# A change to a kernel

A Trainium2 kernel in Tile. Each change is traced through the code before it is run; then its result is given, and at the end why.

## The inputs

From the reference program:

~~~python
kernel_name = 'mk_gnn_resnorm_d2_gnn_r8_6a4e39'
~~~

The reference program's inputs, by name, type and shape:

~~~text
x: float32 [6250, 128]
src: int32 [100000]
dst: int32 [100000]
edge_attr_16: float32 [100000, 16]
L0_gnn_W_m1: float32 [96, 128]
L0_gnn_b_m1: float32 [96]
L0_gnn_W_m2: float32 [96, 128]
L0_gnn_b_m2: float32 [96]
L0_gnn_W_me: float32 [96, 16]
L0_gnn_b_me: float32 [96]
L0_gnn_W_net: float32 [96, 96]
L0_gnn_b_net: float32 [96]
L0_gnn_W_o1: float32 [128, 128]
L0_gnn_b_o1: float32 [128]
L0_gnn_W_o2: float32 [128, 96]
L0_gnn_b_o2: float32 [128]
L1_gnn_eW1: float32 [256, 128]
L1_gnn_eb1: float32 [128]
L1_gnn_eW2: float32 [128, 128]
L1_gnn_eb2: float32 [128]
L1_gnn_nW1: float32 [256, 128]
L1_gnn_nb1: float32 [128]
L1_gnn_nW2: float32 [128, 128]
L1_gnn_nb2: float32 [128]
~~~

## The kernel

This version passes the check below. Parts that the changes do not touch are left out, as marked.

~~~python
from contextlib import ExitStack
import concourse.bass as bass
import concourse.tile as tile
from concourse import mybir
from concourse.masks import make_identity
from concourse._compat import with_exitstack
FP = mybir.dt.float32
BF = mybir.dt.bfloat16
HF = mybir.dt.float16
I32 = mybir.dt.int32
AF = mybir.ActivationFunctionType
ALU = mybir.AluOpType
PE = mybir.EngineType.PE
DVE = mybir.EngineType.DVE
SP = mybir.EngineType.SP
PSUM = bass.MemoryType.PSUM
DRAM = bass.MemoryType.DRAM
MC = 96
RW = 128
BIG = float(1 << 22)
PADV = 200.0
FMAX = 3.4028234663852886e38
DONE = mybir.DependencyInfo(mybir.DependencyClass.Sync, mybir.DependencyReason.DATA)
WHY = "index below its bound by construction"
@with_exitstack
def gnn(ctx, tc, xr, xT, sdt, dfl, eat, wm12, bm12, bme, wme, wnet, wo1, wo2, bo1,
        ew1, eb1, ew2, eb2, nw1, nb1, nw2, nb2, out, parts=None, lead=0):
    nc = tc.nc
    N = out.shape[0]
    NB = xr.shape[0] // 128
    NC = NB + 1
    NT = sdt.shape[0]
    NSTEP = NT + NB - 1
    NSP = -(-NSTEP // 16) * 16
    NG = -(-NSP // 128)
# ... lines 36 to 38 left out
    const = ctx.enter_context(tc.tile_pool(name="const", bufs=1))
    dram = ctx.enter_context(tc.tile_pool(name="dram", bufs=1, space=DRAM))
    idf = const.tile([128, 128], FP)
    make_identity(nc, idf)
    idb = const.tile([128, 128], BF)
    nc.vector.tensor_copy(idb, idf)
    iof = const.tile([128, 128], FP)
    nc.gpsimd.iota(iof, [[1, 128]], base=0, channel_multiplier=0,
                   allow_small_or_imprecise_dtypes=True)
    iop = const.tile([128, 1], FP)
    nc.gpsimd.iota(iop, [[0, 1]], base=0, channel_multiplier=1,
                   allow_small_or_imprecise_dtypes=True)
    iob = const.tile([128, 128], BF)
    nc.vector.tensor_copy(iob, iof)
    ones = const.tile([128, 128], FP)
    nc.vector.memset(ones, 1.0)
    dlT = const.tile([128, NSP], FP)
    gix = const.tile([128, NSP], I32)
    jrow = const.tile([1, NSP], I32)
    eps = const.tile([128, 1], FP)
    nc.vector.memset(eps, 1e-5)
    first = ExitStack()
    l0 = first.enter_context(tc.tile_pool(name="l0", bufs=1))
    upto = ExitStack()
    l0d = upto.enter_context(tc.tile_pool(name="l0d", bufs=1, side="right"))
    trm = l0d.tile([128, 128], BF)
# ... lines 65 to 67 left out
    tri = l0d.tile([128, 128], FP)
    nc.vector.tensor_scalar(tri, trm, 1.0, None, op0=ALU.add)
    ioh = l0d.tile([128, 128, 16], BF)
    nc.vector.tensor_copy(ioh, iob.unsqueeze(2).to_broadcast([128, 128, 16]))
    iol = l0d.tile([128, NC, 16], BF)
    nc.vector.tensor_copy(iol, iob[:, :NC].unsqueeze(2).to_broadcast([128, NC, 16]))
    hib = l0d.tile([128, NSP], BF)
    lob = l0d.tile([128, NSP], BF)
    posA = l0d.tile([128, NSP], I32)
    msg1 = l0.tile([128, NB, 3, MC], BF)
    msg2 = l0d.tile([128, NB, 3, MC], BF)
    m1f = msg1.rearrange("p b h c -> p (b h c)")
    m2f = msg2.rearrange("p b h c -> p (b h c)")
    wea = l0d.tile([128, MC], BF)
    wnet_s = l0.tile([97, MC], FP)
    nc.sync.dma_start(wnet_s, wnet)
    d_hi = dram.tile([NSP, 128], BF, name="d_hi")
    d_dl = dram.tile([NSP, 128], BF, name="d_dl")
    d_ea = dram.tile([NSP, 3, 16 * 128], BF, name="d_ea")
    d_we = dram.tile([3, 16, MC], BF, name="d_we")
    d_j = dram.tile([NG, 128], I32, name="d_j")
    d_A = dram.tile([NB * 128, 128], FP, name="d_A")
    d_b = dram.tile([3, 2 * MC], BF, name="d_b")
    d_e = dram.tile([3, 128], BF, name="d_e")
    d_c = dram.tile([NB, 3, 128], BF, name="d_c")
    def split3(eng, out3, x, scr):
        nc.scalar.copy(out3(0), x)
        eng.tensor_tensor(scr, x, out3(0), ALU.subtract)
        nc.scalar.copy(out3(1), scr)
        eng.tensor_tensor(out3(2), scr, out3(1), ALU.subtract)
    K = len(parts)
    pinfo = []
    for pi, (s0, s1) in enumerate(parts):
        s1e = min(s1, NSTEP)
        NS = -(-(min(NT, s1e - s0) + NB) // 4) * 4
        low = NT - s0 if s1e == NSTEP else max(0, s1e - NB - s0 + 1)
        d_X = dram.tile([(NS + 1) * 128, RW], FP, name=f"d_X{pi}")
        d_G = dram.tile([NS * 128, RW], FP, name=f"d_G{pi}")
        C0 = l0d.tile([128, NC], FP, name=f"C0_{pi}")
        endc = const.tile([128, NB], I32, name=f"endc{pi}")
        bsr = l0.tile([1, NS], I32, name=f"bsr{pi}")
        pinfo.append((s0, s1, s1e, NS, low, d_X, d_G, C0, endc, bsr))
    fills = [[] for _ in parts]
    def hots(pool, u):
        oh = pool.tile([128, 128, 16], BF, name="ohh")
        nc.vector.tensor_tensor(
            oh, ioh, hib[:, u:u + 16].unsqueeze(1).to_broadcast([128, 128, 16]), ALU.is_equal)
        ol = pool.tile([128, NC, 16], BF, name="ohl")
        nc.vector.tensor_tensor(
            ol, iol, lob[:, u:u + 16].unsqueeze(1).to_broadcast([128, NC, 16]), ALU.is_equal)
        return oh, ol
    def prep(pi, p1, p2, ps, fill):
        s0, s1, s1e, NS, low, d_X, d_G, C0, endc, bsr = pinfo[pi]
        for t0 in range(low, NS + 1, 16):
            k = min(16, NS + 1 - t0)
# ... lines 123 to 127 left out
        hp = ps.tile([128, NC], FP, name="hp", bufs=1)
# ... lines 129 to 134 left out
        cnt = p1.tile([128, NC], FP, name="q_cnt")
        nc.vector.tensor_copy(cnt, hp)
        pr = ps.tile([128, 2, NC], FP, name="pr", bufs=1)
        nc.tensor.matmul(pr[:, 0, :], ones, cnt, start=True, stop=True)
        nc.tensor.matmul(pr[:, 1, :], tri, cnt, start=True, stop=True)
        tot = p1.tile([128, NB], FP, name="q_tot")
        nc.vector.tensor_copy(tot, pr[:, 0, :NB])
        tbi = p1.tile([128, NB], I32, name="q_tbi")
        nc.vector.tensor_copy(tbi, tot)
        nc.vector.tensor_scalar(tbi, tbi, 7, None, op0=ALU.arith_shift_right)
        tb = p1.tile([128, NB], FP, name="q_tb")
        nc.vector.tensor_scalar(tb, tbi, 1.0, None, op0=ALU.add)
        ts = p1.tile([128, NB], FP, name="q_ts")
        nc.vector.tensor_tensor_scan(ts, ones[:, :NB], tb, 0.0, op0=ALU.mult, op1=ALU.add)
        nc.vector.tensor_tensor(ts, ts, tb, ALU.subtract)
        ebf = p1.tile([1, NB], FP, name="q_ebf")
        nc.vector.scalar_tensor_tensor(ebf, ts[0:1], 128.0, tot[0:1], op0=ALU.mult, op1=ALU.add)
        pf = ps.tile([NB, 1], FP, name="sm")
        nc.tensor.matmul(pf, ebf, ones[0:1, 0:1], start=True, stop=True)
        fix = p1.tile([NB, 8], I32, name="q_fix")
        nc.vector.tensor_scalar(fix, iof[:NB, :8], 16.0, pf, op0=ALU.mult, op1=ALU.add)
        for i in range(8):
# ... lines 157 to 161 left out
            for o in fills[pi][:len(fills[pi]) - i]:
                tc.add_manual_dep(f.ins, o.ins.name, DONE, reason="the rest is filled first")
# ... lines 164 to 168 left out
        en = p1.tile([128, NB], FP, name="q_en")
        nc.vector.scalar_tensor_tensor(en, C0[:, :NB], -1.0, cnt[:, :NB],
                                       op0=ALU.add, op1=ALU.add)
        emp = p1.tile([128, NB], FP, name="q_emp")
        nc.vector.tensor_scalar(emp, cnt[:, :NB], 0.0, BIG, op0=ALU.is_equal, op1=ALU.mult)
        nc.vector.tensor_tensor(endc, en, emp, ALU.max)
        pb = ps.tile([NB, 1], FP, name="sm")
        nc.tensor.matmul(pb, ts[0:1], ones[0:1, 0:1], start=True, stop=True)
        tsc = p1.tile([NB, 1], FP, name="q_tsc")
        nc.vector.tensor_copy(tsc, pb)
        iot = p1.tile([NB, NS], FP, name="q_iot")
        nc.gpsimd.iota(iot, [[1, NS]], base=0, channel_multiplier=0,
                       allow_small_or_imprecise_dtypes=True)
        cmp = p1.tile([NB, NS], FP, name="q_cmp")
        nc.vector.tensor_scalar(cmp, iot, tsc, None, op0=ALU.is_ge)
        for n0 in range(0, NS, 512):
            n = min(512, NS - n0)
            pq = ps.tile([1, 512], FP, name="sm")
# ... lines 187 to 191 left out
    q1 = q1s.enter_context(tc.tile_pool(name="q1", bufs=1))
    fill = q1.tile([128, 16 * RW], FP, name="fill")
    nc.vector.memset(fill, PADV)
    ng0 = min(NG, -(-parts[0][1] // 128))
    tix = [q1.tile([128, 1], I32, name=f"tix{g}") for g in range(NG)]
    j128 = [q1.tile([128, 1], FP, name=f"j128_{g}") for g in range(NG)]
    def steps(g, p2, ps):
        n = min(128, NSP - g * 128)
        r = slice(g * 128, g * 128 + n)
        sd = p2.tile([128, 256], I32, name="sd")
# ... lines 202 to 204 left out
        dl = p2.tile([128, 128], FP, name="dl")
        nc.vector.tensor_scalar(dl[:n], sd[:n, 128:], j128[g][:n], None, op0=ALU.subtract)
        va = p2.tile([128, 128], FP, name="va")
# ... lines 208 to 210 left out
        sv = p2.tile([128, 128], FP, name="sv")
        nc.vector.scalar_tensor_tensor(sv[:n], sd[:n, :128], float(-NB * 128), va[:n],
                                       op0=ALU.add, op1=ALU.mult)
        svi = p2.tile([128, 3, 128], I32, name="svi")
# ... lines 215 to 217 left out
        rw = p2.tile([128, 3, 128], BF, name="rw")
# ... lines 219 to 222 left out
        pt = ps.tile([128, 3, 128], BF, name="pt")
        for k in range(3):
            nc.tensor.transpose(pt[:, k, :n], rw[:n, k], idb[:n, :n])
        nc.scalar.copy(hib[:, r], pt[:, 0, :n])
        nc.scalar.copy(lob[:, r], pt[:, 1, :n])
        nc.scalar.copy(dlT[:, r], pt[:, 2, :n])
        gx = p2.tile([128, 128], FP, name="gx")
        nc.vector.scalar_tensor_tensor(gx[:, :n], lob[:, r], 128.0, hib[:, r],
                                       op0=ALU.mult, op1=ALU.add)
        nc.vector.tensor_scalar(gix[:, r], gx[:, :n], float(NB * 128 - 1), None, op0=ALU.min)
    def features(g, p1, eng):
        n = min(128, NSP - g * 128)
        ei = p1.tile([128, 16 * 128], FP, name="ei")
# ... lines 236 to 239 left out
        for c in range(0, 2048 + 3 * 256, 256):
            if c < 2048:
                if c % 512 == 0:
                    eh = p1.tile([128, 3, 512], BF, name="eh", bufs=3)
                q[c] = (eh[:n, :, c % 512:c % 512 + 256],
                        p1.tile([128, 256], FP, name="es", bufs=4)[:n], eh)
                nc.scalar.copy(q[c][0][:, 0], ei[:n, c:c + 256])
            a = c - 256
            if a in q:
                nc.vector.tensor_tensor(q[a][1], ei[:n, a:a + 256], q[a][0][:, 0], ALU.subtract)
            a -= 256
            if a in q:
                nc.scalar.copy(q[a][0][:, 1], q[a][1])
            a -= 256
            if a in q:
# ... lines 255 to 258 left out
    with ExitStack() as c2:
        p0 = c2.enter_context(tc.tile_pool(name="p0", bufs=1))
        fl = p0.tile([128, 2, NT], I32)
        ab = p0.tile([128, 2, NT], FP)
        ss = p0.tile([128, NT], FP)
        ww = p0.tile([128, NT], FP)
        scr = p0.tile([128, NT], FP)
        jcl = p0.tile([128, NG], I32)
        sidx = p0.tile([128, NG], FP)
        nc.gpsimd.iota(sidx, [[128, NG]], base=0, channel_multiplier=1,
                       allow_small_or_imprecise_dtypes=True)
        def where(c0, c1, gs):
# ... lines 271 to 288 left out
            for g in gs:
                tj = p0.tile([128, 2], FP, name="tj", bufs=2)
# ... lines 291 to 296 left out
                jc = p0.tile([128, 1], FP, name="jc", bufs=2)
# ... lines 298 to 301 left out
        p1 = c2.enter_context(tc.tile_pool(name="pa", bufs=1))
        p2 = c2.enter_context(tc.tile_pool(name="pb", bufs=2))
        ps = c2.enter_context(tc.tile_pool(name="ps_p", bufs=2, space=PSUM))
        for g in range(ng0):
            steps(g, p2, ps)
        def rest():
            we = p1.tile([16, MC], FP, name="we")
            nc.sync.dma_start(we, wme)
            weh = p1.tile([16, 3, MC], BF, name="weh")
            wes = p1.tile([16, MC], FP, name="wes")
# ... lines 312 to 315 left out
            wm_s = p1.tile([128, 2 * MC], FP, name="wm_s")
            nc.sync.dma_start(wm_s, wm12)
            bm_s = p1.tile([1, 2 * MC], FP, name="bm_s")
            nc.sync.dma_start(bm_s, bm12.unsqueeze(0))
            be_s = p1.tile([1, MC], FP, name="be_s")
            nc.sync.dma_start(be_s, bme.unsqueeze(0))
            nc.gpsimd.tensor_tensor(bm_s[:, :MC], bm_s[:, :MC], be_s, ALU.add)
            b3 = p1.tile([1, 3, 2 * MC], BF, name="b3")
            bs = p1.tile([1, 2 * MC], FP, name="bs")
            split3(nc.gpsimd, lambda i: b3[:, i], bm_s, bs)
            nc.sync.dma_start(d_b, b3)
            bm3 = p1.tile([3, 2 * MC], BF, name="bm3")
            nc.sync.dma_start(bm3, d_b)
            on3 = p1.tile([3, 128], BF, name="on3")
# ... lines 330 to 332 left out
            for b0 in range(0, NB, 4):
                nb = min(4, NB - b0)
                xt = p1.tile([128, 512], FP, name="xt", bufs=10)
                nc.sync.dma_start(xt[:, :nb * 128], xT[:, b0 * 128:(b0 + nb) * 128])
                xts.append(xt)
            for b0 in range(0, NB, 4):
                nb = min(4, NB - b0)
                xt = xts[b0 // 4]
                ms = p1.tile([128, 2, 4, MC], FP, name="ms", bufs=3)
                for k in range(0, nb, 2):
                    nk = min(2, nb - k)
                    pm = ps.tile([128, 2, 2 * MC], FP, name="pm")
# ... lines 345 to 348 left out
                    for t, m in ((1, msg2), (0, msg1)):
                        b = slice(b0 + k, b0 + k + nk)
                        x = pm[:, :nk, t * MC:(t + 1) * MC]
                        nc.scalar.copy(m[:, b, 0, :], x)
                        nc.vector.tensor_tensor(ms[:, t, k:k + nk], x, m[:, b, 0, :],
                                                ALU.subtract)
                yield
                for t, m in ((1, msg2), (0, msg1)):
                    b = slice(b0, b0 + nb)
                    nc.scalar.copy(m[:, b, 1, :], ms[:, t, :nb])
                    e = nc.vector if t else nc.gpsimd
                    e.tensor_tensor(m[:, b, 2, :], ms[:, t, :nb], m[:, b, 1, :], ALU.subtract)
# ... lines 361 to 371 left out
    def split_c(pool, C):
        hi = pool.tile([128, NC], BF, name="Chi")
        nc.vector.tensor_copy(hi, C)
        lo = pool.tile([128, NC], HF, name="Clo")
        nc.vector.tensor_tensor(lo, C, hi, ALU.subtract)
        return hi, lo
    def slots(pi, ld, oh, w, cw, hc, psn, psh):
        s0, s1, s1e, NS, low, d_X, d_G, C0, endc, bsr = pinfo[pi]
        n = -(-(s1e - s0) // 4)
        G = [dict() for _ in range(n)]
        rows, ohs = {}, {}
        def load(u):
            if u < s1e:
                nu = min(16, s1e - u)
                rows[u] = ld.tile([128, 16, 128], BF, name="hr")
                nc.sync.dma_start(rows[u][:, :nu], d_hi[u:u + nu].partition_broadcast(128))
        C = [None, None]
        load(s0)
        for i in range(-1, n + 2):
            if 0 <= i - 1 < n and (i - 1) % 2 == 0:
                Ca = C0
                if i > 1:
                    Ca = hc.tile([128, NC], FP, name="Ca")
                    nc.vector.tensor_tensor(Ca, C[0], C[1], ALU.add)
                C[:] = split_c(hc, Ca)
            g1 = G[i - 1] if 0 <= i - 1 < n else None
            g2 = G[i - 2] if 0 <= i - 2 < n else None
            if g1:
                nq = g1["nq"]
                sh = w.tile([128, 4, 128], BF, name="sh")
                nc.scalar.activation(sh[:, :nq], g1["ph"][:, :nq], AF.Relu)
                g1["sh"], g1["Ch"], g1["Cl"] = sh, C[0], []
            if g2:
                rk = w.tile([128, 4], FP, name="rk")
            for k in range(4):
                if g1 and k < g1["nq"]:
                    g1["Cl"].append(C[1])
                    Cn = cw.tile([128, NC], HF, name="Cn")
                    nc.vector.tensor_tensor(Cn, C[1], g1["pn"][:, k, :], ALU.add)
                    C[1] = Cn
                if g2 and k < g2["nq"]:
                    j2 = w.tile([128, NC], FP, name="j2")
                    nc.vector.scalar_tensor_tensor(
                        j2, g2["pg"][:, k, :], 1.0, g2["ohl"][:, :, g2["q"] + k], op0=ALU.mult,
                        op1=ALU.mult, accum_out=rk[:, k:k + 1])
            if g2:
                s = s0 + 4 * (i - 2)
                nc.scalar.copy(posA[:, s:s + g2["nq"]], rk[:, :g2["nq"]])
                g2.clear()
            if i + 1 < n:
                g = G[i + 1]
                s = s0 + 4 * (i + 1)
                q = (s - s0) % 16
                if q == 0:
                    load(s + 16)
                    ohs[s] = hots(oh, s)
                nq = min(4, s1e - s)
                hT = w.tile([128, 4, 128], BF, name="hT")
                nc.vector.tensor_scalar(hT[:, :nq], rows[s - q][:, q:q + nq], iop, None,
                                        op0=ALU.is_equal)
                g.update(q=q, nq=nq, hT=hT, ohh=ohs[s - q][0], ohl=ohs[s - q][1])
            if 0 <= i < n:
                g = G[i]
                ph = psh.tile([128, 4, 128], FP, name="ph")
                for k in range(g["nq"]):
                    nc.tensor.matmul(ph[:, k, :], g["hT"][:, k, :], g["hT"][:, k, :],
                                     start=True, stop=False)
                    nc.tensor.matmul(ph[:, k, :], idb, trm, start=False, stop=True)
                g["ph"] = ph
            if i >= 0 and (i < n or g1):
                sn = psn.tile([128, 2, 4, NC], FP, name="sn")
            if 0 <= i < n:
                for k in range(g["nq"]):
                    nc.tensor.matmul(sn[:, 0, k, :], g["ohh"][:, :, g["q"] + k],
                                     g["ohl"][:, :, g["q"] + k], start=True, stop=True)
                g["pn"] = sn[:, 0]
            if g1:
                for k in range(g1["nq"]):
                    nc.tensor.matmul(sn[:, 1, k, :], g1["hT"][:, k, :], g1["Ch"],
                                     start=True, stop=False)
                    nc.tensor.matmul(sn[:, 1, k, :], g1["hT"][:, k, :], g1["Cl"][k],
                                     start=False, stop=False)
                    nc.tensor.matmul(sn[:, 1, k, :], g1["sh"][:, k, :],
                                     g1["ohl"][:, :, g1["q"] + k], start=False, stop=True)
                g1["pg"] = sn[:, 1]
            yield s0 + 4 * max(0, i - 1)
    def d_phase(pi, ld, w, Rs, psp):
        s0, s1, s1e, NS, low, d_X, d_G, C0, endc, bsr = pinfo[pi]
        n = -(-(s1e - s0) // 4)
        G = [dict() for _ in range(n)]
        scs = []
        sup = {}
        def load(u):
            if u >= s1e:
                return
            nu = min(16, s1e - u)
            dr = ld.tile([128, 16, 128], BF, name="dr")
            nc.sync.dma_start(dr[:, :nu], d_dl[u:u + nu].partition_broadcast(128))
            ea = ld.tile([128, 16, 128], BF, name="ea")
            for h in range(0, 8, 3):
                nh = min(3, 8 - h)
                nc.sync.dma_start(
                    ea[16 * h:16 * (h + nh), :nu],
                    d_ea[u:u + nu, :nh].rearrange("s h (c e) -> (h c) s e", c=16))
            sup[u] = [dr, ea]
        load(s0)
        for i in range(-1, n + 1):
            if i >= 1:
                g = G[i - 1]
                s, nq = s0 + 4 * (i - 1), g["nq"]
                R = Rs[(i - 1) % len(Rs)]
                nc.scalar.copy(R[:, :nq, :MC], g["pp"][:, :nq, :])
                nc.scalar.copy(R[:, :nq, MC], hib[:, s:s + nq])
                for k in range(nq):
                    x = nc.gpsimd.indirect_dma_start(
                        out=d_X, out_offset=bass.IndirectOffsetOnAxis(
                            ap=posA[:, s + k:s + k + 1], axis=0),
                        in_=R[:, k, :], in_offset=None, bounds_check=NS * 128 - 1,
                        oob_is_err=False)
                    for o in scs[1:]:
                        tc.declare_no_dep(x.ins, o.ins, reason="slots are distinct")
                    for o in scs[:1] or fills[pi]:
                        tc.add_manual_dep(x.ins, o.ins.name, DONE,
                                          reason="slots are filled first")
                    scs.append(x)
                g.clear()
            if i + 1 < n:
                g = G[i + 1]
                s = s0 + 4 * (i + 1)
                q = (s - s0) % 16
                if q == 0:
                    load(s + 16)
                    _, jv = nc.values_load_multi_w_load_instructions(
                        jrow[0:1, s:min(s + 16, s1e)], engines=[PE], min_val=0, max_val=NB - 1,
                        skip_runtime_bounds_check_because=WHY)
                    sup[s].append(jv)
                nq = min(4, s1e - s)
                dr, ea, jv = sup[s - q]
                oT = w.tile([128, 4, 128], BF, name="oT")
                nc.vector.tensor_scalar(oT[:, :nq], dr[:, q:q + nq], iop, None, op0=ALU.is_equal)
                g.update(q=q, nq=nq, oT=oT, ea=ea, jv=jv)
            if 0 <= i < n:
                g = G[i]
                pp = psp.tile([128, 4, MC], FP, name="pp")
                for k in range(g["nq"]):
                    nc.tensor.matmul(pp[:, k, :], g["ea"][:, g["q"] + k, :], wea,
                                     start=True, stop=False)
                    for h in range(3):
                        nc.tensor.matmul(
                            pp[:, k, :], g["oT"][:, k, :],
                            m2f[:, bass.ds(g["jv"][g["q"] + k] * (3 * MC) + h * MC, MC)],
                            start=False, stop=(h == 2))
                g["pp"] = pp
            yield
    def s_phase(pi, cs, wx, w, wl, pss):
        s0, s1, s1e, NS, low, d_X, d_G, C0, endc, bsr = pinfo[pi]
        RTs, AGs, Lp, Sp = cs
        n = NS // 4
        G = [dict() for _ in range(n)]
        bv = None
        def load(i):
            if i < n:
                X = wx.tile([128, 4, RW], FP, name="X")
                nc.sync.dma_start(
                    X, d_X[i * 512:(i + 1) * 512].rearrange("(k p) c -> p k c", k=4))
                G[i]["X"] = X
        def at(i):
            return G[i] if 0 <= i < n else None
        for i in range(3):
            load(i)
        for i in range(-1, n + 9):
            load(i + 3)
            g = at(i - 1)
            if g:
                L = wl.tile([128, 513], BF, name="L", bufs=2)
                nc.scalar.copy(L[:, 1:], g["pl"].rearrange("p k e -> p (k e)"))
                nc.scalar.copy(L[:, 0:1], Lp)
                Lp = L[:, 512:513]
                g["L"] = L
            g = at(i - 3)
            if g:
                U = w.tile([128, 4, MC], FP, name="U")
                nc.vector.tensor_tensor(U, g["pE"], g["X"][:, :, :MC], ALU.add)
                g["U"] = U
            g = at(i - 5)
            if g:
                g["RT"] = RTs[i % 2]
                nc.scalar.activation(g["RT"][:MC, :], g["pU"].rearrange("p k e -> p (k e)"),
                                     AF.Relu)
            g = at(i + 1)
            if g:
                lb = w.tile([128, 4], BF, name="lb")
                nc.vector.tensor_copy(lb, g["X"][:, :, MC])
                g["lb"] = lb
            g = at(i - 7)
            if g:
                SC = w.tile([MC, 512], FP, name="SC")
                nc.vector.tensor_tensor_scan(SC, g["me"], g["pM"], Sp, op0=ALU.mult, op1=ALU.max)
                Sp = SC[:, 511:512]
                g["SC"] = SC
            g = at(i - 9)
            if g:
                AG = AGs[i % 2]
                nc.scalar.copy(AG[:, :, :MC], g["pT"])
                nc.scalar.dma_start(
                    d_G[(i - 9) * 512:(i - 8) * 512].rearrange("(k p) c -> p k c", k=4), AG)
                g.clear()
            g = at(i - 1)
            if g:
                L = g["L"]
                oS = w.tile([128, 4, 128], BF, name="oS")
                nc.vector.tensor_scalar(oS.rearrange("p k e -> p (k e)"), L[:, 1:], iop, None,
                                        op0=ALU.is_equal)
                me = wl.tile([MC, 512], BF, name="me")
                nc.vector.tensor_tensor(me, L[:MC, 1:], L[:MC, :512], ALU.is_equal)
                g["oS"], g["me"] = oS, me
            g = at(i)
            if g:
                pl = pss.tile([128, 4, 128], FP, name="pl")
                for k in range(4):
                    nc.tensor.matmul(pl[:, k, :], g["lb"][:, k:k + 1].to_broadcast([128, 128]),
                                     idb, start=True, stop=True)
                g["pl"] = pl
            g = at(i - 2)
            if g:
                if (i - 2) % 4 == 0:
                    t = (i - 2) * 4
                    _, bv = nc.values_load_multi_w_load_instructions(
                        bsr[0:1, t:min(t + 16, NS)], engines=[PE], min_val=0, max_val=NB - 1,
                        skip_runtime_bounds_check_because=WHY)
                pE = pss.tile([128, 4, MC], FP, name="pE")
                for k in range(4):
                    for h in range(3):
                        nc.tensor.matmul(
                            pE[:, k, :], g["oS"][:, k, :],
                            m1f[:, bass.ds(bv[(i - 2) % 4 * 4 + k] * (3 * MC) + h * MC, MC)],
                            start=(h == 0), stop=(h == 2))
                g["pE"] = pE
            g = at(i - 4)
            if g:
                pU = pss.tile([MC, 4, 128], FP, name="pU")
                for k in range(4):
                    nc.tensor.transpose(pU[:, k, :], g["U"][:, k, :], idf)
                g["pU"] = pU
            g = at(i - 6)
            if g:
                pM = pss.tile([MC, 512], FP, name="pM")
                nc.tensor.matmul(pM, wnet_s, g["RT"], start=True, stop=True)
                g["pM"] = pM
            g = at(i - 8)
            if g:
                pT = pss.tile([128, 4, 128], FP, name="pT")[:, :, :MC]
                for k in range(4):
                    nc.tensor.transpose(pT[:, k, :], g["SC"][:, k * 128:(k + 1) * 128],
                                        idf[:MC, :MC])
                g["pT"] = pT
            yield
    def end_rows(pi, b0, nb, a):
        NS, d_G, endc = pinfo[pi][3], pinfo[pi][6], pinfo[pi][8]
        for k in range(nb):
            nc.gpsimd.indirect_dma_start(
                out=a[:, k, :], out_offset=None, in_=d_G,
                in_offset=bass.IndirectOffsetOnAxis(ap=endc[:, b0 + k:b0 + k + 1], axis=0),
                bounds_check=NS * 128 - 1, oob_is_err=False)
    def ends(pi, w):
        if pi == 0:
            nc.gpsimd.memset(aggm, 0.0)
        for b0 in range(0, NB, 4):
            nb = min(4, NB - b0)
            if pi == 0:
                end_rows(pi, b0, nb, aggm[:, b0:b0 + nb, :])
            else:
                a = w.tile([128, 4, MC], FP, name="ea")[:, :nb]
                nc.gpsimd.memset(a, 0.0)
                end_rows(pi, b0, nb, a)
                nc.vector.tensor_tensor(aggm[:, b0:b0 + nb, :], aggm[:, b0:b0 + nb, :], a, ALU.max)
            yield
    def mix(main, *others):
        main, n = main
        others = [[g, k, 0] for g, k in others]
        i = 0
        for _ in main:
            i += 1
            for o in others:
                while o[2] < o[1] and o[2] * n < i * o[1]:
                    next(o[0], None)
                    o[2] += 1
        for o in others:
            while o[2] < o[1]:
                next(o[0], None)
                o[2] += 1
    def nd(pi):
        return -(-(pinfo[pi][2] - pinfo[pi][0]) // 4) + 2
    right = dict(side="right")
    c2 = upto
    if True:
        lr = c2.enter_context(tc.tile_pool(name="xr", bufs=2, **right))
        oh = c2.enter_context(tc.tile_pool(name="xo", bufs=2, **right))
        w = c2.enter_context(tc.tile_pool(name="xw", bufs=3, **right))
        cw = c2.enter_context(tc.tile_pool(name="xc", bufs=12, **right))
        hc = c2.enter_context(tc.tile_pool(name="xh", bufs=3, **right))
        rp = c2.enter_context(tc.tile_pool(name="xp", bufs=1, **right))
        psn = c2.enter_context(tc.tile_pool(name="xn", bufs=1, space=PSUM, **right))
        Rs = []
        for i in range(3):
            r = rp.tile([128, 4, RW], FP, name=f"R{i}")
            nc.vector.memset(r[:, :, MC + 1:], 0.0)
            Rs.append(r)
        done = [0]
        def slot_gen():
            for pi in range(K):
                for v in slots(pi, lr, oh, w, cw, hc, psn, psn):
                    done[0] = v
                    yield
                done[0] = pinfo[pi][1]
        sg = slot_gen()
        def d_gen(pi):
            s = pinfo[pi][0]
            for i, _ in enumerate(d_phase(pi, lr, w, Rs, psn)):
                while done[0] < min(s + 4 * (i + 2), pinfo[pi][2]):
                    next(sg)
                yield
        def d_lead(pi):
            s = pinfo[pi][0]
            while done[0] < min(s + 8, pinfo[pi][2]):
                next(sg)
        eng = {PE, DVE, mybir.EngineType.Activation}
        with tc.manual_schedule(engines=eng):
            with ExitStack() as c3:
                p1 = c3.enter_context(tc.tile_pool(name="ya", bufs=1))
                p2 = c3.enter_context(tc.tile_pool(name="yb", bufs=2))
                ps = c3.enter_context(tc.tile_pool(name="yp", bufs=1, space=PSUM))
                def later():
                    for g in range(ng0, NG):
                        steps(g, p2, ps)
                        yield
                    for pi in range(1, K):
                        yield from prep(pi, q1, p2, ps, fill)
                    for g in range(ng0, NG):
                        yield from features(g, p1, nc.sync)
                nl = NG - ng0 + 11 * (NG - ng0) + sum(
                    (pinfo[p][1] - pinfo[p][0]) // 16 + 2 for p in range(1, K))
                d_lead(0)
                mix((d_gen(0), nd(0)), (later(), nl), (sg, lead))
            q1s.close()
            with ExitStack() as c3:
                cp = c3.enter_context(tc.tile_pool(name="sc", bufs=1))
                wx = c3.enter_context(tc.tile_pool(name="sx", bufs=7))
                ws = c3.enter_context(tc.tile_pool(name="sw", bufs=2))
                wl = c3.enter_context(tc.tile_pool(name="sl", bufs=8))
                pss = c3.enter_context(tc.tile_pool(name="sp", bufs=1, space=PSUM))
                RTs = []
                for i in range(2):
                    t = cp.tile([97, 512], FP, name=f"RT{i}")
                    nc.vector.memset(t[96:97, :], 1.0)
                    RTs.append(t)
                AGs = []
                for i in range(2):
                    t = cp.tile([128, 4, RW], FP, name=f"AG{i}")
                    nc.vector.memset(t[:, :, MC:], 0.0)
                    AGs.append(t)
                Lp = cp.tile([128, 1], BF, name="L0")
                nc.vector.memset(Lp, 255.0)
                Sp = cp.tile([MC, 1], FP, name="S0")
                nc.vector.memset(Sp, 0.0)
                cs = (RTs, AGs, Lp, Sp)
                def s_gen(pi):
                    return s_phase(pi, cs, wx, ws, wl, pss), pinfo[pi][3] // 4 + 10
                for pi in range(1, K):
                    d_lead(pi)
                    mix((d_gen(pi), nd(pi)), s_gen(pi - 1))
                upto.close()
                keep = ctx.enter_context(tc.tile_pool(name="keep", bufs=1, **right))
                aggm = keep.tile([128, NB, MC], FP)
                mix(s_gen(K - 1), *[(ends(p, ws), 13) for p in range(K - 1)])
    first.close()
    x1 = keep.tile([128, NB, 128], FP)
    x1T = keep.tile([128, NB * 128], FP)
    Bt = keep.tile([128, NB * 128], FP)
    with ExitStack() as c2:
        p1 = c2.enter_context(tc.tile_pool(name="n1", bufs=1))
        w = c2.enter_context(tc.tile_pool(name="nw", bufs=3))
        ps = c2.enter_context(tc.tile_pool(name="np", bufs=2, space=PSUM))
        wo1_s = p1.tile([128, 128], FP)
        nc.sync.dma_start(wo1_s, wo1)
        wo2_s = p1.tile([97, 128], FP)
        nc.sync.dma_start(wo2_s, wo2)
        bo = p1.tile([97, 128], FP)
        nc.sync.dma_start(bo[96:97, :], bo1)
        nc.vector.tensor_tensor(wo2_s[96:97, :], wo2_s[96:97, :], bo[96:97, :], ALU.add)
        ew1_s = p1.tile([128, 256], FP)
        nc.sync.dma_start(ew1_s, ew1)
        eb1_s = p1.tile([128, 128], FP)
        nc.sync.dma_start(eb1_s, eb1.partition_broadcast(128))
        aTs = []
        for i in range(2):
            aT = p1.tile([97, 512], FP, name=f"aT{i}")
            nc.vector.memset(aT[96:97, :], 1.0)
            aTs.append(aT)
        bs = list(range(0, NB, 4))
        Q = [dict() for _ in bs]
        def rows(t):
            q, b0 = Q[t], bs[t]
            nb = min(4, NB - b0)
            c = slice(b0 * 128, (b0 + nb) * 128)
            q["xt"] = w.tile([128, 512], FP, name="xt2")
            nc.sync.dma_start(q["xt"][:, :nb * 128], xT[:, c])
            q["xb"] = w.tile([128, 4, 128], FP, name="xb")
            nc.sync.dma_start(q["xb"][:, :nb], xr[c].rearrange("(k p) c -> p k c", k=nb))
            ag = aggm[:, b0:b0 + nb, :]
            if K > 1:
                a = w.tile([128, 4, MC], FP, name="ea")[:, :nb]
                nc.vector.memset(a, 0.0)
                end_rows(K - 1, b0, nb, a)
                nc.vector.tensor_tensor(ag, ag, a, ALU.max)
            else:
                nc.vector.memset(ag, 0.0)
                end_rows(0, b0, nb, ag)
            fin = w.tile([128, 4, MC], FP, name="fin")
            nc.vector.tensor_scalar(fin[:, :nb], ag, FMAX, 0.0, op0=ALU.min, op1=ALU.max)
            nc.vector.scalar_tensor_tensor(fin[:, :nb], ag, FMAX, fin[:, :nb], op0=ALU.is_lt,
                                           op1=ALU.mult)
            q["fin"] = fin
        def out_mlp(t):
            q, b0 = Q[t], bs[t]
            nb = min(4, NB - b0)
            pa = ps.tile([MC, 4, 128], FP, name="pa")
            for k in range(nb):
                nc.tensor.transpose(pa[:, k, :], q["fin"][:, k, :], idf)
            aT = aTs[t % 2]
            nc.scalar.copy(aT[:MC, :nb * 128], pa[:, :nb, :].rearrange("p k e -> p (k e)"))
            po = ps.tile([128, 4, 128], FP, name="po")
            for k in range(nb):
                kk = slice(k * 128, (k + 1) * 128)
                nc.tensor.matmul(po[:, k, :], q["xt"][:, kk], wo1_s, start=True, stop=False)
                nc.tensor.matmul(po[:, k, :], aT[:, kk], wo2_s, start=False, stop=True)
            h = w.tile([128, 4, 128], FP, name="h")
            nc.vector.tensor_tensor(h[:, :nb], po[:, :nb], q["xb"][:, :nb], ALU.add)
            st = w.tile([128, 4, 6], FP, name="st")
            mv = w.tile([128, 4, 2], FP, name="mv")
            for k in range(nb):
                nc.vector.bn_stats(st[:, k, :], h[:, k, :])
            for k in range(nb):
                nc.vector.bn_aggr(mv[:, k, :], st[:, k, :])
            q["h"], q["mv"] = h, mv
        def scales(w, mv, nb, rs, nm):
            sd = w.tile([128, nb], FP, name="sd")
            nc.scalar.activation(sd, mv[:, :nb, 1], AF.Sqrt, bias=eps)
            nc.vector.reciprocal(rs[:, :nb], sd)
            nc.vector.scalar_tensor_tensor(nm[:, :nb], mv[:, :nb, 0], -1.0, rs[:, :nb],
                                           op0=ALU.mult, op1=ALU.mult)
        def norm(t):
            q, b0 = Q[t], bs[t]
            nb = min(4, NB - b0)
            rs = w.tile([128, 4], FP, name="rs")
            nm = w.tile([128, 4], FP, name="nm")
            scales(w, q["mv"], nb, rs, nm)
            for k in range(nb):
                nc.scalar.activation(x1[:, b0 + k, :], q["h"][:, k, :], AF.Identity,
                                     bias=nm[:, k:k + 1], scale=rs[:, k:k + 1])
        def edge_tables(t):
            q, b0 = Q[t], bs[t]
            nb = min(4, NB - b0)
            c = slice(b0 * 128, (b0 + nb) * 128)
            px = ps.tile([128, 4, 128], FP, name="px")
            for k in range(nb):
                nc.tensor.transpose(px[:, k, :], x1[:, b0 + k, :], idf)
            nc.scalar.copy(x1T[:, c], px[:, :nb].rearrange("p k e -> p (k e)"))
            A = w.tile([128, 4, 128], FP, name="A")
            for k in range(0, nb, 2):
                nk = min(2, nb - k)
                pab = ps.tile([128, 2, 256], FP, name="pab")
                for i in range(nk):
                    b = b0 + k + i
                    nc.tensor.matmul(pab[:, i, :], x1T[:, b * 128:(b + 1) * 128], ew1_s,
                                     start=True, stop=True)
                nc.scalar.copy(A[:, k:k + nk, :], pab[:, :nk, :128])
                b = b0 + k
                nc.vector.tensor_tensor(
                    Bt[:, b * 128:(b + nk) * 128].rearrange("p (k c) -> p k c", k=nk),
                    pab[:, :nk, 128:],
                    eb1_s.unsqueeze(1).to_broadcast([128, nk, 128]), ALU.add)
            nc.sync.dma_start(d_A[c].rearrange("(k p) c -> p k c", k=nb), A[:, :nb])
            q.clear()
        nt = len(bs)
        for t in range(nt + 3):
            for d, f in ((0, rows), (3, edge_tables), (2, norm), (1, out_mlp)):
                if 0 <= t - d < nt:
                    f(t - d)
    keep2 = ctx.enter_context(tc.tile_pool(name="keep2", bufs=1))
    acc = keep2.tile([128, NB * 129], FP)
    nc.vector.memset(acc, 0.0)
    pre = keep2.tile([128, NB * 128], FP)
    W2 = keep2.tile([128, 128], FP)
    e9 = keep2.tile([9, 128], BF)
    with ExitStack() as c2:
        hp = c2.enter_context(tc.tile_pool(name="lh", bufs=1))
        ld = c2.enter_context(tc.tile_pool(name="ll", bufs=2))
        ga = c2.enter_context(tc.tile_pool(name="lg", bufs=3))
        w = c2.enter_context(tc.tile_pool(name="lw", bufs=3))
        ps = c2.enter_context(tc.tile_pool(name="lp", bufs=2, space=PSUM))
        ps4 = c2.enter_context(tc.tile_pool(name="lq", bufs=4, space=PSUM))
        ps1 = c2.enter_context(tc.tile_pool(name="lr", bufs=1, space=PSUM))
        hs = []
        for i in range(3):
            h = hp.tile([128, 4, 129], FP, name=f"h{i}")
            nc.vector.memset(h[:, :, 128:129], 1.0)
            hs.append(h)
        def aside():
            nw1_s = hp.tile([128, 2, 128], FP)
            nc.sync.dma_start(nw1_s, nw1.rearrange("(t p) c -> p t c", t=2))
            nb1_s = hp.tile([128, 1], FP)
            nc.sync.dma_start(nb1_s, nb1)
            nb2_s = hp.tile([128, 128], FP)
            nc.sync.dma_start(nb2_s, nb2.partition_broadcast(128))
            e2 = hp.tile([128, 129], FP)
            nc.sync.dma_start(e2[:, :128], ew2)
            nc.sync.dma_start(e2[:, 128:129], eb2)
            pw = ps1.tile([128, 512], FP, name="pw")
            nc.tensor.transpose(pw[:, :128], e2[:, :128], idf)
            eT = hp.tile([128, 128], FP)
            nc.scalar.copy(eT, pw[:, :128])
            yield
            pw = ps1.tile([128, 512], FP, name="pw")
            nc.tensor.matmul(pw[:, :128], eT, nw1_s[:, 1, :], start=True, stop=True)
            nc.scalar.copy(W2, pw[:, :128])
            yield
            pw = ps1.tile([128, 512], FP, name="pw")
            nc.tensor.matmul(pw[0:1, :128], e2[:, 128:129], nw1_s[:, 1, :], start=True, stop=True)
            er = hp.tile([1, 4, 128], FP)
            nc.scalar.copy(er[:, 3], pw[0:1, :128])
            e3 = hp.tile([1, 3, 128], BF)
            split3(nc.vector, lambda i: e3[:, i], er[:, 3], er[:, 0])
# ... lines 905 to 908 left out
            for b0 in range(0, NB, 4):
                nb = min(4, NB - b0)
                c = slice(b0 * 128, (b0 + nb) * 128)
                pw = ps1.tile([128, 512], FP, name="pw")
# ... lines 913 to 920 left out
        for u in range(0, NSTEP, 16):
            nu = min(16, NSTEP - u)
            dr = ld.tile([128, 16, 128], BF, name="dr")
# ... lines 924 to 927 left out
            for q in range(0, nu, 4):
# ... lines 929 to 931 left out
                a = ga.tile([128, 4, 128], FP, name="ga")
# ... lines 933 to 936 left out
                oT = w.tile([128, 4, 128], FP, name="oT2")
# ... lines 938 to 942 left out
                pz = ps.tile([128, 4, 128], FP, name="pz")
# ... lines 944 to 949 left out
                for k in range(nq):
                    oE = w.tile([128, 128], FP, name="oE")
                    nc.vector.tensor_scalar(oE, iob, dlT[:, s + k:s + k + 1], None,
                                            op0=ALU.is_equal)
                    pS = ps4.tile([128, 129], FP, name="pS")
# ... lines 955 to 959 left out
    with ExitStack() as c2:
        p1 = c2.enter_context(tc.tile_pool(name="m1", bufs=1))
        w = c2.enter_context(tc.tile_pool(name="mw", bufs=3))
        ps = c2.enter_context(tc.tile_pool(name="mp", bufs=2, space=PSUM))
        nw2_s = p1.tile([128, 128], FP)
        nc.sync.dma_start(nw2_s, nw2)
        a3 = acc.rearrange("p (b c) -> p b c", b=NB)
        pC = ps.tile([128, 4, 128], FP, name="pS")
        nc.tensor.transpose(pC[:NB, 0, :], a3[:, :, 128], idf)
        c3 = p1.tile([NB, 3, 128], BF)
        cs = p1.tile([NB, 2, 128], FP)
        nc.scalar.copy(cs[:, 1], pC[:NB, 0, :])
        split3(nc.vector, lambda i: c3[:, i], cs[:, 1], cs[:, 0])
        nc.sync.dma_start(d_c, c3)
        c9 = p1.tile([9, NB * 128], BF)
# ... lines 975 to 978 left out
        mv = p1.tile([128, NB, 2], FP)
        rs = p1.tile([128, NB], FP)
        nm = p1.tile([128, NB], FP)
        bs = list(range(0, NB, 4))
        Q = [dict() for _ in bs]
        def sums(t):
            q, b0 = Q[t], bs[t]
            nb = min(4, NB - b0)
            pS = ps.tile([128, 4, 128], FP, name="pS")
            for k in range(nb):
                nc.tensor.transpose(pS[:, k, :], a3[:, b0 + k, :128], idf)
            sT = w.tile([128, 512], FP, name="sT")
            nc.scalar.copy(sT[:, :nb * 128], pS[:, :nb].rearrange("p k e -> p (k e)"))
            q["sT"] = sT
        def hidden(t):
            q, b0 = Q[t], bs[t]
            nb = min(4, NB - b0)
            n = nb * 128
            c = slice(b0 * 128, (b0 + nb) * 128)
            ph = ps.tile([128, 512], FP, name="phT")
            nc.tensor.matmul(ph[:, :n], W2, q["sT"][:, :n], start=True, stop=False)
            nc.tensor.matmul(ph[:, :n], e9, c9[:, c], start=False, stop=True)
            hT = w.tile([128, 512], FP, name="hT2")
            nc.vector.tensor_tensor(hT[:, :n], ph[:, :n], pre[:, c], ALU.add)
            nc.scalar.activation(hT[:, :n], hT[:, :n], AF.Gelu)
            q["hT"] = hT
        def update(t):
            q, b0 = Q[t], bs[t]
            nb = min(4, NB - b0)
            pu = ps.tile([128, 4, 128], FP, name="pu")
# ... lines 1009 to 1012 left out
            st = w.tile([128, 4, 6], FP, name="st2")
# ... lines 1014 to 1018 left out
        def finish(b0, b1):
            scales(p1, mv[:, b0:b1], b1 - b0, rs[:, b0:b1], nm[:, b0:b1])
            for g0 in range(b0, b1, 4):
                nb = min(4, b1 - g0)
                o = w.tile([128, 4, 128], FP, name="o")
# ... lines 1024 to 1048 left out
def layout(x, src, dst, edge_attr_16, L0_gnn_W_m1, L0_gnn_b_m1, L0_gnn_W_m2, L0_gnn_b_m2,
# ... lines 1050 to 1054 left out
    N, E = x.shape[0], src.shape[0]
    NB, NT = -(-N // 128), -(-E // 128)
    xr = np.zeros((NB * 128, 128), np.float32)
    xr[:N] = a(x)
    st = np.full((NT * 128,), NB * 128 - 1, np.int32)
    dt = st.copy()
    st[:E] = a(src)
    dt[:E] = a(dst)
# ... lines 1063 to 1067 left out
    d = dict(
# ... lines 1069 to 1078 left out
        nb1=a(L1_gnn_nb1)[:, None], nw2=a(L1_gnn_nW2), nb2=a(L1_gnn_nb2))
    return {k: np.ascontiguousarray(v) for k, v in d.items()}, (N, 128)
def kernel(**inputs):
    import concourse.bacc as bacc
    from concourse.bass_utils import run_bass_kernel_spmd
    arrays, shape = layout(**inputs)
    nc = bacc.Bacc("TRN2", target_bir_lowering=False, num_devices=1)
    args = {k: nc.dram_tensor(f"in_{k}", v.shape, mybir.dt.from_np(v.dtype),
                              kind="ExternalInput").ap() for k, v in arrays.items()}
    out = nc.dram_tensor("out_0", shape, FP, kind="ExternalOutput").ap()
    with tile.TileContext(nc) as tc:
        gnn(tc, out=out, **args)
    r = run_bass_kernel_spmd(nc, [{f"in_{k}": v for k, v in arrays.items()}], core_ids=[0])
    return r.results[0]["out_0"]
~~~

## The check

Each version is built for the chip and then run in the instruction-level simulator with its race detector on. The run must end, and the outputs must be finite and agree with the reference within bounds. A version can fail by a data race, a semaphore race, a deadlock, NaN or inf, wrong values, a read of memory that it has not written, or a refusal by the build. The simulator fills memory that was never written with NaN and refuses most reads of bytes that still belong to an earlier tile. Tile gives a tile its slot at its first write; tiles of one tag take their slots in the order in which the code first writes them, while other ready work may be reordered; a deadlock over slots is found when the kernel is built.

## Change 1, to the kernel above

~~~diff
--- before.py
+++ after.py
@@ -539,7 +539,7 @@
             return G[i] if 0 <= i < n else None
         for i in range(3):
             load(i)
-        for i in range(-1, n + 9):
+        for i in range(-1, n + 10):
             load(i + 3)
             g = at(i - 1)
             if g:
@@ -569,12 +569,13 @@
                 nc.vector.tensor_tensor_scan(SC, g["me"], g["pM"], Sp, op0=ALU.mult, op1=ALU.max)
                 Sp = SC[:, 511:512]
                 g["SC"] = SC
+            if at(i - 10):
+                nc.scalar.dma_start(
+                    d_G[(i - 10) * 512:(i - 9) * 512].rearrange("(k p) c -> p k c", k=4),
+                    AGs[(i - 1) % 3])
             g = at(i - 9)
             if g:
-                AG = AGs[i % 2]
-                nc.scalar.copy(AG[:, :, :MC], g["pT"])
-                nc.scalar.dma_start(
-                    d_G[(i - 9) * 512:(i - 8) * 512].rearrange("(k p) c -> p k c", k=4), AG)
+                nc.scalar.copy(AGs[i % 3][:, :, :MC], g["pT"])
                 g.clear()
             g = at(i - 1)
             if g:
@@ -726,7 +727,7 @@
                     nc.vector.memset(t[96:97, :], 1.0)
                     RTs.append(t)
                 AGs = []
-                for i in range(2):
+                for i in range(3):
                     t = cp.tile([128, 4, RW], FP, name=f"AG{i}")
                     nc.vector.memset(t[:, :, MC:], 0.0)
                     AGs.append(t)
@@ -736,7 +737,7 @@
                 nc.vector.memset(Sp, 0.0)
                 cs = (RTs, AGs, Lp, Sp)
                 def s_gen(pi):
-                    return s_phase(pi, cs, wx, ws, wl, pss), pinfo[pi][3] // 4 + 10
+                    return s_phase(pi, cs, wx, ws, wl, pss), pinfo[pi][3] // 4 + 11
                 for pi in range(1, K):
                     d_lead(pi)
                     mix((d_gen(pi), nd(pi)), s_gen(pi - 1))
~~~

### Trace

1. The diff, hunk by hunk.
   - Hunk 1: the `s_phase` loop grows from `range(-1, n + 9)` to `range(-1, n + 10)`, one more trip.
   - Hunk 2: the store to `d_G` leaves the `at(i - 9)` block and becomes a block of its own, placed before it and guarded by `if at(i - 10):`. Its source is `AGs[(i - 1) % 3]` and its rows are `(i - 10) * 512` to `(i - 9) * 512`. The copy from PSUM `pT` now writes `AGs[i % 3]`; `g.clear()` stays.
   - Hunk 3: three AG buffers in pool `sc` (bufs=1) in place of two, with the new name `AG2`.
   - Hunk 4: the trip count handed to `mix` becomes `NS // 4 + 11`.

2. Hunk 1, the trip counts. The values -1 to n + 9 are n + 11 trips, each with one `yield`. `s_gen` returns `pinfo[pi][3] // 4 + 11`, which is n + 11. The old pair was n + 10 and n + 10. As the secondary generator in `mix`, the generator is pulled exactly n + 11 times; as main it runs to its end. The two agree.

3. Do the other stages misbehave on the extra trip i = n + 9? `load(n + 12)` fails `i < n`. `at(i - 1)`, `at(i - 3)` and so on up to `at(i - 8)` ask for n + 8 down to n + 1, and `at(i - 9)` asks for n; each returns None. `at(i - 10)` asks for n - 1, the last group. The extra trip was added for exactly that delayed store, and the indices allow it.

4. Hunk 3, space and initial values. One AG tile is 4 * 128 * 4 = 2048 bytes per partition, so the growth is 2 KiB. The total cannot be formed from the printed lines, because parts is not given. Columns MC and up of each buffer are set by `nc.vector.memset(t[:, :, MC:], 0.0)` inside the enlarged loop, `AG2` included, and the copy covers columns below MC. Each buffer would therefore be fully written before a store reads it.

5. Hunk 2, buffer pairing. Group j is copied at trip i = j + 9 into `AGs[(j + 9) % 3]`. Its store belongs to trip i = j + 10 and reads `AGs[(j + 9) % 3]`, the same buffer. For j = 0 that is trip 9, buffer 0, then trip 10, buffer 9 % 3 = 0. For j = 5 it is trip 14, buffer 2, then trip 15, buffer 14 % 3 = 2. For j = n - 1 it is trip n + 8, then trip n + 9, again the same buffer. The rows (i - 10) * 512 = j * 512 are right too. The buffer is rewritten at trip j + 12, and Tile would order that copy behind the store. Index arithmetic is sound.

6. Is the store's guard true on the trips where it must be? `at` is `return G[i] if 0 <= i < n else None`, so it returns the dictionary of the group, and `if at(i - 10):` tests that dictionary for truth. An empty dictionary is false in Python. What the dictionary of group i - 10 holds on trip i therefore decides.
   - `G = [dict() for _ in range(n)]` starts every group empty.
   - `load` sets `G[i]["X"]`, so a group is non-empty from its load on, and later stages add `lb`, `pl`, `L`, `pE`, `U`, `RT`, `pM`, `SC`, `pT`.
   - In the `at(i - 9)` block, `g.clear()` empties the group after the copy. That line is kept by the change.

7. The guard by hand.
   - Trip 9: `at(-1)` is None, so no store. `at(0)` holds `pT`, is copied to AG0, and `g.clear()` makes G[0] equal to {}.
   - Trip 10: `at(0)` returns {}, false, so no store. Then group 1 is copied to AG1 and cleared.
   - Trip 15: `at(5)` was cleared on trip 14, {}, no store. Group 6 is copied to AG0 and cleared.
   - Trip n + 9: `at(n - 1)` was cleared on trip n + 8, {}, no store.

   Can anything refill a cleared group? `load(i + 3)` touches only later groups, and the other stages work on i + 1 down to i - 8, never on i - 10. Hence the guard is false on every trip, and the `nc.scalar.dma_start` into `d_G` is never emitted for any part.

8. Does something else write `d_G`? It is created by `dram.tile([NS * 128, RW], FP, name=f"d_G{pi}")`. In the printed lines the only write to it was the store in `s_phase`. `prep` unpacks the name along with the whole tuple, and parts of `prep` are left out. What is printed there, the range `low` to `NS + 1` and the `fills` list that the scatters into `d_X` wait on, fits `d_X`, with its (NS + 1) * 128 rows, and not `d_G`, with NS * 128. No printed line fills `d_G`.

9. Who reads `d_G`? `end_rows` issues `nc.gpsimd.indirect_dma_start(out=a[:, k, :], ..., in_=d_G, ...)` for every block, from `ends` for parts before the last and from `rows` for the last part. This holds for K = 1 too, through `end_rows(0, b0, nb, ag)`. Indices come from `endc`: a node with edges in the part has a row inside the bound, and an empty node gets at least BIG, which `oob_is_err=False` skips. Every node that is the `src` of an edge in the part thus gathers a row of `d_G` that no instruction has written. The read is of a DRAM tile with no first write, so it has neither a slot given by a write nor any content but the NaN fill.

10. How would this first show? The gather itself is the first bad access; it lies before any arithmetic on its result. If the gather were let through, NaN would reach `aggm`, where `ALU.max`, then `min`/`max` with FMAX and `is_lt` follow; that chain could spread the NaN or hide it as wrong finite numbers. Either comes later than the read of unwritten memory.

11. The remaining places, briefly. The copy is a ScalarE read of PSUM into SBUF, legal as before, and `g.clear()` only drops Python references. With the stores gone, the AG buffers are written by one engine and read by nobody, so they bring no new wait. Removing the producer of `d_G` leaves the gathers with no semaphore to wait on for it, so no cycle of waits arises, and no race either, since there is no competing write.

12. Forecast. The rotation, rows and trip counts are right, but the truth test on a dictionary that `g.clear()` emptied one trip earlier suppresses every store, on every schedule. `d_G` is then gathered without ever having been written. A read of unwritten memory ranks first, NaN in an output second, and wrong finite values after that.

Verdict before the run: it reads memory that it has not written, or goes out of bounds (chance of passing: 2 in 100).

### Result

The version produced NaN or inf.

~~~text
NonfiniteError: d_G1_120 has 12288 nan elements, 100% of the runs that the gather moves
~~~

## Trying a fix

Step 7 found it: `g.clear()` leaves an empty dictionary, so `if at(i - 10):` is never true and no store is emitted. The message names `d_G1_120`, all 12288 elements of the gather NaN, as `end_rows` reads unwritten rows. A repair needs a guard by index, not by truth.

~~~diff
--- before.py
+++ after.py
@@ -570,5 +570,5 @@
                 Sp = SC[:, 511:512]
                 g["SC"] = SC
-            if at(i - 10):
+            if at(i - 10) is not None:
                 nc.scalar.dma_start(
                     d_G[(i - 10) * 512:(i - 9) * 512].rearrange("(k p) c -> p k c", k=4),
~~~

`at(i - 10)` is None only outside 0 to n - 1, so the store is emitted on trips 10 to n + 9, once for each group, from the buffer copied one trip before. Buffer pairing, rows and trip counts agree. What remains is the space for the third AG buffer, which the failing run already held, and the order of reuse across parts, where a new `s_phase` rewrites buffer 0 behind the last stores; Tile tracks that. Chance of passing: 93 in 100.

The patched version passed the check.

The patched version passed: with the stores emitted, the gathers from `d_G` read written rows, and the longer loop and third AG buffer hold up. It was not run on a chip. The patch cures the fault and gives up no part of the change. "A repair needs a guard by index" is too strong: moving `g.clear()` behind the delayed store would do too.

## Why change 1 failed

The deciding rule is Python's, applied to the code: an empty dictionary counts as false, though `at` still returns it for a valid index. Before the change the store stood inside the `at(i - 9)` block, ahead of `g.clear()`, where the dictionary still held `pT`. A chip would be harmed too, since no printed instruction would put results into `d_G`: the gathers would return whatever the memory held (not run).

The trace in hindsight. The cause was reached; steps 6 and 7 decided it and hold. The trip counts (n + 11), the buffer pairing and the 2048 bytes recount correctly, and the patched version's pass agrees with them.

Step 12 is false in ranking "NaN in an output second" behind a separate refusal of an unwritten read, and the verdict followed it: the check reported the unwritten read as NaN at the gather itself. Step 9's "neither a slot given by a write" was a guess about placement; the build went through and the run reached the gather.

Step 8 rested partly on left-out `prep` lines. The NaN in 100% of the moved runs settles that nothing there filled those rows.

Step 11 is false in saying that the AG buffers "are written by one engine": `nc.vector.memset(t[:, :, MC:], 0.0)` writes their upper columns and `nc.scalar.copy` the lower ones. The forecast did not rest on it.

To carry over. When a stage is delayed by a trip in a software pipeline, check whether its guard tests the index or the state dictionary, and whether an earlier stage's `clear()` has emptied that dictionary by then.
